# Final output stage: in-place finish in the FFN accumulator, a third buffer for the residual input, and one semaphore for the output stores

A Trainium2 kernel in raw Bass, reviewed for correctness before it was run.

## The reference

~~~python
import numpy as np
import jax
import jax.numpy as jnp
def _softmax(x, axis=-1):
    return jax.nn.softmax(x, axis=axis)
def _gelu(x):
    return jax.nn.gelu(x, approximate=True)
def _silu(x):
    return jax.nn.silu(x)
def _sigmoid(x):
    return jax.nn.sigmoid(x)
def _layernorm(x, axis=-1, eps=1e-05):
    m = jnp.mean(x, axis=axis, keepdims=True)
    v = jnp.var(x, axis=axis, keepdims=True)
    return (x - m) / jnp.sqrt(v + eps)
def _scatter_add(tgt, idx, src, axis=0):
    return tgt.at[idx].add(src)
def _segment_sum(src, seg, n):
    return jax.ops.segment_sum(src, seg, n)
kernel_name = 'mk_recurrent_d1_jaxref_r4_c4e8fe'
def setup_inputs(seed: int=0):
    np.random.seed(seed)
    _w = jnp.asarray
    def _L0_attn_setup():
        import jax, jax.numpy as jnp
        import numpy as np
        B, N, E = (4, 1024, 512)
        H_DIM = 512
        HEADS = 16
        DH = H_DIM // HEADS
        LN_EPS = 1e-05
        def _heads(t):
            b, n, _ = t.shape
            return t.reshape(b, n, HEADS, DH).transpose(0, 2, 1, 3)
        def _layernorm(x, g, b):
            mu = jnp.mean(x, axis=-1, keepdims=True)
            var = jnp.mean(jnp.square(x - mu), axis=-1, keepdims=True)
            return (x - mu) * jax.lax.rsqrt(var + LN_EPS) * g + b
        key = jax.random.key(seed)
        ks = jax.random.split(key, 10)
        s = 1.0 / np.sqrt(E)
        so = 1.0 / np.sqrt(H_DIM)
        return {'x': jax.random.normal(ks[0], (B, N, E), jnp.float32), 'Wqk': jax.random.normal(ks[1], (E, H_DIM), jnp.float32) * s, 'bqk': jnp.zeros((H_DIM,), jnp.float32), 'Wv': jax.random.normal(ks[2], (E, H_DIM), jnp.float32) * s, 'bv': jnp.zeros((H_DIM,), jnp.float32), 'Wu': jax.random.normal(ks[3], (E, H_DIM), jnp.float32) * s, 'bu': jnp.zeros((H_DIM,), jnp.float32), 'Wo': jax.random.normal(ks[4], (H_DIM, E), jnp.float32) * so, 'bo': jnp.zeros((E,), jnp.float32), 'ln_g': jnp.ones((H_DIM,), jnp.float32), 'ln_b': jnp.zeros((H_DIM,), jnp.float32)}
    _L0_attn_in = _L0_attn_setup()
    def _L0_ffn_setup():
        import jax, jax.numpy as jnp
        import numpy as np
        DIM_IN = 512
        DIM_HIDDEN = 2048
        key = jax.random.key(seed)
        k_x, k_g, k_u, k_d = jax.random.split(key, 4)
        s_in = 1.0 / np.sqrt(DIM_IN)
        s_hid = 1.0 / np.sqrt(DIM_HIDDEN)
        x = jax.random.normal(k_x, (4, 512, DIM_IN), dtype=jnp.float32)
        w_gate = jax.random.uniform(k_g, (DIM_HIDDEN, DIM_IN), jnp.float32, -s_in, s_in)
        w_up = jax.random.uniform(k_u, (DIM_HIDDEN, DIM_IN), jnp.float32, -s_in, s_in)
        w_down = jax.random.uniform(k_d, (DIM_IN, DIM_HIDDEN), jnp.float32, -s_hid, s_hid)
        return {'x': x, 'w_gate': w_gate, 'w_up': w_up, 'w_down': w_down}
    _L0_ffn_in = _L0_ffn_setup()
    _d = {'L0_attn_x': _L0_attn_in['x'], 'L0_attn_Wqk': _L0_attn_in['Wqk'], 'L0_attn_bqk': _L0_attn_in['bqk'], 'L0_attn_Wv': _L0_attn_in['Wv'], 'L0_attn_bv': _L0_attn_in['bv'], 'L0_attn_Wu': _L0_attn_in['Wu'], 'L0_attn_bu': _L0_attn_in['bu'], 'L0_attn_Wo': _L0_attn_in['Wo'], 'L0_attn_bo': _L0_attn_in['bo'], 'L0_attn_ln_g': _L0_attn_in['ln_g'], 'L0_attn_ln_b': _L0_attn_in['ln_b'], 'L0_ffn_w_gate': _L0_ffn_in['w_gate'], 'L0_ffn_w_up': _L0_ffn_in['w_up'], 'L0_ffn_w_down': _L0_ffn_in['w_down']}
    _x0 = _d['L0_attn_x']
    _d['L0_attn_x'] = jax.random.normal(jax.random.fold_in(jax.random.key(seed), 1), (1, 2048, 512), dtype=_x0.dtype)
    del _x0
    return _d
def reference(L0_attn_x, L0_attn_Wqk, L0_attn_bqk, L0_attn_Wv, L0_attn_bv, L0_attn_Wu, L0_attn_bu, L0_attn_Wo, L0_attn_bo, L0_attn_ln_g, L0_attn_ln_b, L0_ffn_w_gate, L0_ffn_w_up, L0_ffn_w_down):
    def _L0_attn_ref(x, Wqk, bqk, Wv, bv, Wu, bu, Wo, bo, ln_g, ln_b):
        import jax, jax.numpy as jnp
        import numpy as np
        B, N, E = (4, 1024, 512)
        H_DIM = 512
        HEADS = 16
        DH = H_DIM // HEADS
        LN_EPS = 1e-05
        def _heads(t):
            b, n, _ = t.shape
            return t.reshape(b, n, HEADS, DH).transpose(0, 2, 1, 3)
        def _layernorm(x, g, b):
            mu = jnp.mean(x, axis=-1, keepdims=True)
            var = jnp.mean(jnp.square(x - mu), axis=-1, keepdims=True)
            return (x - mu) * jax.lax.rsqrt(var + LN_EPS) * g + b
        q = x @ Wqk + bqk
        k = x @ Wqk + bqk
        v = jax.nn.silu(x @ Wv + bv)
        u = jax.nn.silu(x @ Wu + bu)
        q = jax.nn.elu(_heads(q))
        kh = jax.nn.elu(_heads(k))
        vh = _heads(v)
        kv = jnp.einsum('bhnd,bhne->bhde', kh, vh)
        out = jnp.einsum('bhnd,bhde->bhne', q, kv)
        out = out.transpose(0, 2, 1, 3).reshape(x.shape[0], x.shape[1], H_DIM)
        out = _layernorm(out, ln_g, ln_b)
        out = u * out
        return out @ Wo + bo
    def _L0_ffn_ref(x, w_gate, w_up, w_down):
        import jax, jax.numpy as jnp
        import numpy as np
        DIM_IN = 512
        DIM_HIDDEN = 2048
        gate = jnp.einsum('bsd,hd->bsh', x, w_gate)
        up = jnp.einsum('bsd,hd->bsh', x, w_up)
        gated = jax.nn.silu(gate) * up
        return jnp.einsum('bsh,dh->bsd', gated, w_down)
    x = L0_attn_x
    xn = _layernorm(x, axis=-1)
    s = _L0_attn_ref(xn, L0_attn_Wqk, L0_attn_bqk, L0_attn_Wv, L0_attn_bv, L0_attn_Wu, L0_attn_bu, L0_attn_Wo, L0_attn_bo, L0_attn_ln_g, L0_attn_ln_b)
    g = _silu(_L0_ffn_ref(xn, L0_ffn_w_gate, L0_ffn_w_up, L0_ffn_w_down))
    x = x + s * g
    return x
_drawn_inputs = setup_inputs
def setup_inputs(seed=0):
    import zlib
    import numpy as np
    out = dict(_drawn_inputs(seed))
    spreads = {'L0_attn_bqk': (0.0, 0.458),
     'L0_attn_bv': (0.0, 0.569),
     'L0_attn_bu': (0.0, 0.8),
     'L0_attn_bo': (0.0, 0.8),
     'L0_attn_ln_g': (1.0, 0.6),
     'L0_attn_ln_b': (0.0, 0.8)}
    factors = {}
    for name, (base, spread) in spreads.items():
        noise = np.random.default_rng([zlib.crc32(name.encode()), seed]).standard_normal(out[name].shape)
        drawn = base * np.exp(spread * noise) if base else spread * noise
        out[name] = jnp.asarray(drawn.astype(out[name].dtype))
    for name, factor in factors.items():
        out[name] = (out[name] * factor).astype(out[name].dtype)
    return out
~~~

## The kernel before

This version passed the check below.

~~~python
from contextlib import ExitStack
import numpy as np
import concourse.bass as bass
from concourse import mybir
from concourse.alu_op_type import AluOpType as ALU
ACT = mybir.ActivationFunctionType
F32 = mybir.dt.float32
F32R = mybir.dt.float32r
P = 128
TILE = 512
EPS = 1e-5
DH = 32
def build(nc, x, xT, wqk, wv, wu, wo, wg, wup, wd, bqk, bu, bo, ln_g, ln_b, bv, outT):
    N, D = x.shape
    NT = N // TILE
    NB = TILE // P
    NK = D // P
    NC = wg.shape[0]
    assert D == TILE and NT == 4 and NB == 4 and NK == 4 and NC % 2 == 0
    W_UNITS = 4 * NK
    C_UNITS = 3
    HALF = P // DH
    ctx = ExitStack()
    with ctx:
        def sb(name, shape, dt=F32):
            return ctx.enter_context(nc.sbuf_tensor(name, shape, dt))
        def sem(name):
            return ctx.enter_context(nc.semaphore(name))
        xn_hi = sb("xn_hi", [P, NK, N], F32R)
        xn_lo = sb("xn_lo", [P, NK, N], F32R)
        kf = sb("kf", [P, NK, N])
        st = sb("st", [P, NK, N])
        region_hi = [sb(f"region{r}_hi", [P, NK, TILE], F32R) for r in range(2)]
        region_lo = [sb(f"region{r}_lo", [P, NK, TILE], F32R) for r in range(2)]
        stage = sb("stage", [P, NK, TILE])
        cur_hi = sb("cur_hi", [P, NK, TILE], F32R)
        cur_lo = sb("cur_lo", [P, NK, TILE], F32R)
        kcur = sb("kcur", [P, NK, TILE])
        nat = sb("nat", [P, NB, TILE])
        tmp = sb("tmp", [P, 2, TILE])
        kvblk = sb("kvblk", [P, NK, P])
        cols = sb("cols", [P, 5, NK])
        ident = sb("ident", [P, P])
        stats = sb("stats", [P, NB, 6])
        mean, mean_sum, mean_dif, dev_sum, var_in, var_out = (
            sb(name, [P, NB]) for name in ("mean", "mean_sum", "mean_dif", "dev_sum", "var_in", "var_out"))
        veps = sb("veps", [P, NB])
        rstd = sb("rstd", [P, NB])
        half = sb("half", [P, NB])
        k_nat = st[:, :, 3 * TILE:4 * TILE]
        v_nat = st[:, :, TILE:2 * TILE]
        bv_all = st[:, 0, 2 * TILE:3 * TILE]
        xt_buffer = (kcur, stage)
        BQK, BU, BO, LNG, LNB = range(5)
        bank = [ctx.enter_context(nc.psum_tensor(f"bank{b}", [P, TILE], F32)) for b in range(8)]
        consts_loaded = sem("consts_loaded")
        x_loaded = [sem(f"x_loaded{b}") for b in range(NB)]
        w_loaded = [sem(f"w_loaded{k}") for k in range(NK)]
        xt_loaded = [sem(f"xt_loaded{i}") for i in range(2)]
        out_stored = [sem(f"out_stored{m}") for m in range(NK)]
        ident_zeroed = sem("ident_zeroed")
        ident_ready = sem("ident_ready")
        half_ready = sem("half_ready")
        w_hi = sem("w_hi")
        w_split = sem("w_split")
        ln_stats = sem("ln_stats")
        ln_halves = sem("ln_halves")
        ln_terms = sem("ln_terms")
        ln_veps = sem("ln_veps")
        ln_rstd = sem("ln_rstd")
        nat_ready = sem("nat_ready")
        xt_ready = sem("xt_ready")
        x_hi = sem("x_hi")
        x_split = sem("x_split")
        xn_kept = sem("xn_kept")
        kt_ready = sem("kt_ready")
        exp_done = sem("exp_done")
        expm1_done = sem("expm1_done")
        kt_done = sem("kt_done")
        v_ready = sem("v_ready")
        v_biased = sem("v_biased")
        v_done = sem("v_done")
        knat_ready = sem("knat_ready")
        knat_done = sem("knat_done")
        kv_ready = sem("kv_ready")
        kv_added = sem("kv_added")
        k_kept = sem("k_kept")
        k_back = sem("k_back")
        f_zeroed = sem("f_zeroed")
        ut_ready = sem("ut_ready")
        ut_done = sem("ut_done")
        o_ready = sem("o_ready")
        zt_ready = sem("zt_ready")
        zg_done = sem("zg_done")
        y_done = sem("y_done")
        y_hi = sem("y_hi")
        y_split = sem("y_split")
        s_ready = sem("s_ready")
        s_done = sem("s_done")
        gate_ready = sem("gate_ready")
        up_ready = sem("up_ready")
        gate_done = sem("gate_done")
        h_done = sem("h_done")
        h_hi = sem("h_hi")
        h_split = sem("h_split")
        f_ready = sem("f_ready")
        sums_taken = sem("sums_taken")
        g_done = sem("g_done")
        sg_done = [sem(f"sg_done{i}") for i in range(2)]
        out_done = [sem(f"out_done{i}") for i in range(2)]
        block = ctx.enter_context(nc.Block())
        def f32(ap):
            return ap.bitcast(F32)
        def wait_alone(eng, semaphore, value):
            eng.wait_ge(ident_ready, 1)
            eng.wait_ge(semaphore, value)
        def cols_of(t):
            return bass.ds(t * TILE, TILE)
        def chunk_units(c):
            return W_UNITS + C_UNITS * c
        def finish_out(eng, t, groups, times, plus):
            for i, m in enumerate(groups):
                eng.wait_ge(g_done, NK * t + m + 1)
                eng.tensor_tensor(nat[:, m, :], nat[:, m, :], st[:, m, cols_of((t + 1) % NT)], ALU.mult)\
                   .then_inc(times, 1)
            eng.wait_ge(xt_loaded[t % 2], 16 * (t // 2 + 1))
            for i, m in enumerate(groups):
                eng.wait_ge(times, len(groups) * t + i + 1)
                eng.tensor_tensor(nat[:, m, :], nat[:, m, :], xt_buffer[t % 2][:, m, :], ALU.add).then_inc(plus, 1)
        @block.sync
        def _(sp):
            def load_x(t, block_of_tile):
                sp.dma_start(nat[:, block_of_tile, :], x[bass.ds(t * TILE + block_of_tile * P, P), :])\
                  .then_inc(x_loaded[block_of_tile], 16)
            def load_w(dram, k):
                sp.dma_start(stage[:, k, :], dram[k, :, :]).then_inc(w_loaded[k], 16)
            def load_chunk(c):
                for u, dram in enumerate((wg, wup, wd)):
                    sp.wait_ge(w_split, chunk_units(c) - C_UNITS + u + 1)
                    sp.dma_start(stage[:, u, :], dram[bass.ds(c, 1), :, :].rearrange("a p n -> p (a n)"))\
                      .then_inc(w_loaded[u], 16)
            for b in range(NB):
                load_x(0, b)
            for k in range(NK):
                load_w(wqk, k)
            for dst, src in ((cols[:, BQK, :], bqk), (cols[:, BU, :], bu), (cols[:, BO, :], bo),
                             (cols[:, LNG, :], ln_g), (cols[:, LNB, :], ln_b), (bv_all, bv.partition_broadcast(P))):
                sp.dma_start(dst, src).then_inc(consts_loaded, 16)
            for k in range(NK):
                sp.wait_ge(w_split, k + 1)
                load_w(wv, k)
            def keep_tile(t):
                sp.wait_ge(x_split, NB * (t + 1))
                sp.dma_start(f32(xn_hi[:, :, cols_of(t)]), f32(cur_hi[:, :, :])).then_inc(xn_kept, 16)
                sp.dma_start(f32(xn_lo[:, :, cols_of(t)]), f32(cur_lo[:, :, :])).then_inc(xn_kept, 16)
            with sp.Fori(0, NT - 1) as t:
                keep_tile(t)
                sp.wait_ge(xt_ready, NB * (t + 1))
                for b in range(NB):
                    load_x(t + 1, b)
            for k in range(NK):
                sp.wait_ge(w_split, NK + k + 1)
                load_w(wu, k)
            keep_tile(NT - 1)
            for k in range(NK):
                sp.wait_ge(w_split, 2 * NK + k + 1)
                load_w(wo, k)
            for u, dram in enumerate((wg, wup, wd)):
                sp.wait_ge(w_split, W_UNITS - NK + u + 1)
                sp.dma_start(stage[:, u, :], dram[0, :, :]).then_inc(w_loaded[u], 16)
            with sp.Fori(0, NT - 1) as s:
                sp.wait_ge(o_ready, NB * (s + 1))
                sp.dma_start(kcur[:, :, :], kf[:, :, cols_of(s)]).then_inc(k_back, 16)
            with sp.Fori(1, NC) as c:
                load_chunk(c)
            sp.wait_ge(o_ready, NB * NT)
            sp.dma_start(xt_buffer[0][:, :, :], xT[:, :, 0:TILE]).then_inc(xt_loaded[0], 16)
            sp.wait_ge(w_split, chunk_units(NC))
            sp.dma_start(xt_buffer[1][:, :, :], xT[:, :, TILE:2 * TILE]).then_inc(xt_loaded[1], 16)
            for t in range(NT):
                for m in (2, 0, 3, 1):
                    sp.wait_ge(out_done[m // 2], NK // 2 * t + m % 2 + 1)
                    sp.dma_start(outT[:, m, t * TILE:(t + 1) * TILE], nat[:, m, :]).then_inc(out_stored[m], 16)
                if t + 2 < NT:
                    sp.dma_start(xt_buffer[t % 2][:, :, :], xT[:, :, (t + 2) * TILE:(t + 3) * TILE])\
                      .then_inc(xt_loaded[t % 2], 16)
            for m in range(NK):
                sp.wait_ge(out_stored[m], 16 * NT)
        @block.gpsimd
        def _(pool):
            def power(n):
                pool.wait_ge(ln_veps, n + 1)
                pool.tensor_tensor(rstd[:, :], veps[:, :], half[:, :], ALU.pow).then_inc(ln_rstd, 1)
            pool.memset(half[:, :], -0.5).then_inc(half_ready, 1)
            pool.memset(ident[:, :], 0.0).then_inc(ident_zeroed, 1)
            pool.wait_ge(ident_zeroed, 1)
            pool.affine_select(out=ident[:, :], in_=ident[:, :], compare_op=ALU.not_equal, fill=1.0,
                               base=0, pattern=[[-1, P]], channel_multiplier=1).then_inc(ident_ready, 1)
            pool.wait_ge(half_ready, 1)
            power(0)
            with pool.Fori(1, 2 * NT - 1) as n:
                power(n)
            pool.wait_ge(k_back, 16 * (NT - 1))
            pool.memset(kf[:, :, :], 0.0).then_inc(f_zeroed, 1)
            power(2 * NT - 1)
            for t in range(NT):
                finish_out(pool, t, range(0, NK // 2), sg_done[0], out_done[0])
        @block.scalar
        def _(act):
            def split_hi(unit, slot, dst, loaded):
                act.wait_ge(w_loaded[slot], loaded)
                act.activation(dst, stage[:, slot, :], ACT.Copy).then_inc(w_hi, 1)
            def split_matrix(j):
                for k in range(NK):
                    split_hi(NK * j + k, k, region_hi[j % 2][:, k, :], 16 * (j + 1))
            def split_chunk_unit(c, r, u):
                split_hi(chunk_units(c) + u, u, region_hi[r][:, u, :], 16 * (c + 5))
            def x_his(t):
                for b in range(NB):
                    act.wait_ge(xt_ready, NB * t + b + 1)
                    if not (isinstance(t, int) and t == 0) and b == 0:
                        act.wait_ge(xn_kept, 32 * t)
                    act.activation(cur_hi[:, :, b * P:(b + 1) * P],
                                   bank[b][:, :].rearrange("p (k n) -> p k n", k=NK), ACT.Copy).then_inc(x_hi, 1)
            def exps(t):
                for m in range(NK):
                    act.wait_ge(kt_ready, NK * t + m + 1)
                    if m >= 2:
                        act.wait_ge(kt_done, NK * t + m - 1)
                    act.activation(tmp[:, m % 2, :], bank[m][:, :], ACT.Exp, bias=cols[:, BQK, m:m + 1])\
                       .then_inc(exp_done, 1)
            def v_silus(t):
                for b in range(NB):
                    act.wait_ge(v_biased, NB * t + b + 1)
                    act.activation(v_nat[:, b, :], v_nat[:, b, :], ACT.Silu).then_inc(v_done, 1)
            def k_nats(t):
                for b in range(NB):
                    act.wait_ge(knat_ready, NB * t + b + 1)
                    act.activation(k_nat[:, b, :], bank[b][:, :], ACT.Copy).then_inc(knat_done, 1)
            split_matrix(0)
            x_his(0)
            act.wait_ge(consts_loaded, 16 * 6)
            split_matrix(1)
            with act.Fori(0, NT - 1) as t:
                exps(t)
                k_nats(t)
                act.dma_start(kf[:, :, cols_of(t)], kcur[:, :, :]).then_inc(k_kept, 16)
                v_silus(t)
                x_his(t + 1)
            exps(NT - 1)
            split_matrix(2)
            k_nats(NT - 1)
            v_silus(NT - 1)
            split_matrix(3)
            def u_silus(s):
                for m in range(NK):
                    wait_alone(act, ut_ready, NK * s + m + 1)
                    act.activation(st[:, m, cols_of(s)], bank[m][:, :], ACT.Silu, bias=cols[:, BU, m:m + 1])\
                       .then_inc(ut_done, 1)
            def s_biases(s, done):
                for m in range(NK):
                    wait_alone(act, s_ready, NK * s + m + 1)
                    act.activation(st[:, m, cols_of(s)], bank[4 + m][:, :], ACT.Identity,
                                   bias=cols[:, BO, m:m + 1]).then_inc(done, 1)
            def y_hi_part(s, m):
                wait_alone(act, y_done, NK * s + m + 1)
                act.activation(cur_hi[:, m, :], st[:, m, cols_of(s)], ACT.Copy).then_inc(y_hi, 1)
            def zg_and_y_hi(s):
                for m in range(NK):
                    act.wait_ge(zt_ready, NK * s + m + 1)
                    act.activation(tmp[:, m % 2, :], bank[4 + m][:, :], ACT.Identity,
                                   bias=cols[:, LNB, m:m + 1], scale=cols[:, LNG, m:m + 1]).then_inc(zg_done, 1)
                    if m >= 1:
                        y_hi_part(s, m - 1)
                y_hi_part(s, NK - 1)
            u_silus(0)
            act.wait_ge(xn_kept, 32 * NT)
            zg_and_y_hi(0)
            with act.Fori(1, NT - 1) as s:
                u_silus(s)
                s_biases(s - 1, s_done)
                zg_and_y_hi(s)
            u_silus(NT - 1)
            for u in range(C_UNITS):
                split_chunk_unit(0, 0, u)
            s_biases(NT - 2, s_done)
            zg_and_y_hi(NT - 1)
            def gate_silu(n, t):
                act.wait_ge(gate_ready, n + 1)
                act.activation(tmp[:, t % 2, :], bank[2 * (t % 2)][:, :], ACT.Silu).then_inc(gate_done, 1)
            def h_hi_part(n, t):
                act.wait_ge(h_done, n + 1)
                act.activation(cur_hi[:, t % 2, :], tmp[:, t % 2, :], ACT.Copy).then_inc(h_hi, 1)
            def c_chunk(c, r):
                last = isinstance(c, int) and c == NC - 1
                for t in range(NT):
                    n, nt = NT * c + t, (t + 1) % NT
                    if not (last and t == NT - 1):
                        gate_silu(n + 1, nt)
                        h_hi_part(n + 1, nt)
                    if not last and t < C_UNITS:
                        split_chunk_unit(c + 1, 1 - r, t)
                    if last:
                        for m in range(NK):
                            act.wait_ge(sums_taken, NK * (n + 1) + m + 1)
                            if t:
                                act.wait_ge(out_stored[m], 16 * t)
                            act.activation(nat[:, m, :], kf[:, m, cols_of(t)], ACT.Silu).then_inc(g_done, 1)
            gate_silu(0, 0)
            act.wait_ge(s_ready, NK * NT)
            h_hi_part(0, 0)
            s_biases(NT - 1, sums_taken)
            with act.Fori(0, NC - 2, 2) as c:
                c_chunk(c, 0)
                c_chunk(c + 1, 1)
            c_chunk(NC - 2, 0)
            c_chunk(NC - 1, 1)
        @block.vector
        def _(dve):
            def split_lo(unit, slot, hi, lo):
                dve.wait_ge(w_hi, unit + 1)
                dve.tensor_tensor(lo, stage[:, slot, :], f32(hi), ALU.subtract).then_inc(w_split, 1)
            def split_matrix(j, units=range(NK)):
                for k in units:
                    split_lo(NK * j + k, k, region_hi[j % 2][:, k, :], region_lo[j % 2][:, k, :])
            def split_chunk_unit(c, r, u):
                split_lo(chunk_units(c) + u, u, region_hi[r][:, u, :], region_lo[r][:, u, :])
            def layernorm(n, source, arrived, meanwhile=None):
                for b in range(NB):
                    arrived(b)
                    dve.bn_stats(stats[:, b, :], source(b)).then_inc(ln_stats, 1)
                mean_e, dev_e, mean_o, dev_o = (stats[:, :, i] for i in (1, 2, 4, 5))
                dve.wait_ge(ln_stats, NB * (n + 1))
                dve.tensor_tensor(mean_sum[:, :], mean_e, mean_o, ALU.add).then_inc(ln_halves, 1)
                dve.tensor_tensor(mean_dif[:, :], mean_e, mean_o, ALU.subtract).then_inc(ln_halves, 1)
                dve.tensor_tensor(dev_sum[:, :], dev_e, dev_o, ALU.add).then_inc(ln_halves, 1)
                dve.wait_ge(ln_halves, 3 * (n + 1))
                dve.tensor_scalar(mean[:, :], mean_sum[:, :], 0.5, None, ALU.mult).then_inc(ln_terms, 1)
                dve.tensor_scalar(var_in[:, :], dev_sum[:, :], 1.0 / D, EPS, ALU.mult, ALU.add).then_inc(ln_terms, 1)
                dve.scalar_tensor_tensor(out=var_out[:, :], in0=mean_dif[:, :], scalar=0.25, in1=mean_dif[:, :],
                                         op0=ALU.mult, op1=ALU.mult).then_inc(ln_terms, 1)
                dve.wait_ge(ln_terms, 3 * (n + 1))
                dve.tensor_tensor(veps[:, :], var_in[:, :], var_out[:, :], ALU.add).then_inc(ln_veps, 1)
                if meanwhile:
                    meanwhile()
                dve.wait_ge(ln_rstd, n + 1)
                for b in range(NB):
                    dve.tensor_scalar(nat[:, b, :], source(b), mean[:, b:b + 1], rstd[:, b:b + 1],
                                      ALU.subtract, ALU.mult).then_inc(nat_ready, 1)
            def layernorm_x(t, meanwhile=None):
                layernorm(t, lambda b: nat[:, b, :], lambda b: dve.wait_ge(x_loaded[b], 16 * (t + 1)), meanwhile)
            def x_los(t):
                for b in range(NB):
                    dve.wait_ge(x_hi, NB * t + b + 1)
                    dve.tensor_tensor(cur_lo[:, :, b * P:(b + 1) * P],
                                      bank[b][:, :].rearrange("p (k n) -> p k n", k=NK),
                                      f32(cur_hi[:, :, b * P:(b + 1) * P]), ALU.subtract).then_inc(x_split, 1)
            def elus(t):
                for m in range(NK):
                    dve.wait_ge(exp_done, NK * t + m + 1)
                    dve.tensor_scalar(tmp[:, m % 2, :], tmp[:, m % 2, :], 1.0, -1.0, ALU.min, ALU.add)\
                       .then_inc(expm1_done, 1)
                    dve.wait_ge(expm1_done, NK * t + m + 1)
                    dve.scalar_tensor_tensor(out=kcur[:, m, :], in0=bank[m][:, :], scalar=cols[:, BQK, m:m + 1],
                                             in1=tmp[:, m % 2, :], op0=ALU.add, op1=ALU.max).then_inc(kt_done, 1)
            def v_biases(t):
                for b in range(NB):
                    dve.wait_ge(v_ready, NB * t + b + 1)
                    dve.tensor_tensor(v_nat[:, b, :], bank[4 + b][:, :], bv_all, ALU.add).then_inc(v_biased, 1)
            def kv_add(t):
                dve.wait_ge(kv_ready, t + 1)
                dve.wait_ge(kv_added, t + 1)
                kv = bank[7][:, :].rearrange("p (m n) -> p m n", m=NK)
                for j in range(HALF):
                    own = slice(j * DH, (j + 1) * DH)
                    add = dve.tensor_tensor(kvblk[own, :, own], kvblk[own, :, own], kv[own, :, own], ALU.add)
                add.then_inc(kv_added, 1)
            dve.memset(kvblk[:, :, :], 0.0).then_inc(kv_added, 1)
            layernorm_x(0, lambda: split_matrix(0, range(0, 2)))
            x_los(0)
            split_matrix(0, range(2, NK))
            dve.wait_ge(consts_loaded, 16 * 6)
            split_matrix(1)
            with dve.Fori(0, NT - 1) as t:
                elus(t)
                layernorm_x(t + 1)
                v_biases(t)
                x_los(t + 1)
                kv_add(t)
                dve.wait_ge(k_kept, 16 * (t + 1))
            elus(NT - 1)
            split_matrix(2)
            v_biases(NT - 1)
            split_matrix(3)
            kv_add(NT - 1)
            def y_product(s, m):
                dve.wait_ge(zg_done, NK * s + m + 1)
                slot = st[:, m, cols_of(s)]
                dve.tensor_tensor(slot, slot, tmp[:, m % 2, :], ALU.mult).then_inc(y_done, 1)
            def y_lo_part(s, m):
                dve.wait_ge(y_hi, NK * s + m + 1)
                dve.tensor_tensor(cur_lo[:, m, :], st[:, m, cols_of(s)], f32(cur_hi[:, m, :]), ALU.subtract)\
                   .then_inc(y_split, 1)
            def b_step(s, first_bank):
                layernorm(NT + s, lambda b: bank[first_bank + b][:, :], lambda b: dve.wait_ge(o_ready, NB * s + b + 1))
                for m in range(NK):
                    y_product(s, m)
                    if m >= 1:
                        y_lo_part(s, m - 1)
                y_lo_part(s, NK - 1)
            b_step(0, 4)
            with dve.Fori(1, NT - 1) as s:
                b_step(s, 0)
            for u in range(C_UNITS):
                split_chunk_unit(0, 0, u)
            b_step(NT - 1, 0)
            def h_product(n, t):
                dve.wait_ge(gate_done, n + 1)
                dve.wait_ge(up_ready, n + 1)
                dve.tensor_tensor(tmp[:, t % 2, :], tmp[:, t % 2, :], bank[2 * (t % 2) + 1][:, :], ALU.mult)\
                   .then_inc(h_done, 1)
            def h_lo_part(n, t):
                dve.wait_ge(h_hi, n + 1)
                dve.tensor_tensor(cur_lo[:, t % 2, :], tmp[:, t % 2, :], f32(cur_hi[:, t % 2, :]), ALU.subtract)\
                   .then_inc(h_split, 1)
            def c_chunk(c, r):
                last = isinstance(c, int) and c == NC - 1
                for t in range(NT):
                    n, nt = NT * c + t, (t + 1) % NT
                    if not (last and t == NT - 1):
                        h_product(n + 1, nt)
                    if not last and t < C_UNITS:
                        split_chunk_unit(c + 1, 1 - r, t)
                    if not (last and t == NT - 1):
                        h_lo_part(n + 1, nt)
                    for m in range(NK):
                        dve.wait_ge(f_ready, NK * n + m + 1)
                        dve.tensor_tensor(kf[:, m, cols_of(t)], kf[:, m, cols_of(t)], bank[4 + m][:, :], ALU.add)\
                           .then_inc(sums_taken, 1)
                    if last:
                        finish_out(dve, t, range(NK // 2, NK), sg_done[1], out_done[1])
            h_product(0, 0)
            h_lo_part(0, 0)
            dve.wait_ge(f_zeroed, 1)
            with dve.Fori(0, NC - 2, 2) as c:
                c_chunk(c, 0)
                c_chunk(c + 1, 1)
            c_chunk(NC - 2, 0)
            c_chunk(NC - 1, 1)
        @block.tensor
        def _(pe):
            def product(out, w, a, first, last):
                pe.matmul(out, w[0], a[0], start=first, stop=False)
                pe.matmul(out, w[0], a[1], start=False, stop=False)
                return pe.matmul(out, w[1], a[0], start=False, stop=last)
            def weight(r, k, m):
                return region_hi[r][:, k, m * P:(m + 1) * P], region_lo[r][:, k, m * P:(m + 1) * P]
            def xn(k, t):
                return xn_hi[:, k, cols_of(t)], xn_lo[:, k, cols_of(t)]
            def current(k, tokens=slice(0, TILE)):
                return cur_hi[:, k, tokens], cur_lo[:, k, tokens]
            def transpose_x(t):
                for b in range(NB):
                    if not (isinstance(t, int) and t == 0):
                        pe.wait_ge(knat_done, NB * (t - 1) + b + 1)
                    pe.wait_ge(nat_ready, NB * t + b + 1)
                    for k in range(NK):
                        last = pe.transpose(bank[b][:, k * P:(k + 1) * P], nat[:, b, k * P:(k + 1) * P], ident[:, :])
                    last.then_inc(xt_ready, 1)
            def project_k(t):
                pe.wait_ge(x_split, NB * (t + 1))
                for m in range(NK):
                    for k in range(NK):
                        if m == 0:
                            pe.wait_ge(w_split, k + 1)
                        last = product(bank[m][:, :], weight(0, k, m), current(k), k == 0, k == NK - 1)
                    last.then_inc(kt_ready, 1)
            def project_v(t, blocks):
                pe.wait_ge(w_split, 2 * NK)
                for b in blocks:
                    if b == NB - 1:
                        pe.wait_ge(kv_added, t + 1)
                    for k in range(NK):
                        last = product(bank[4 + b][:, :], current(k, slice(b * P, (b + 1) * P)),
                                       (region_hi[1][:, k, :], region_lo[1][:, k, :]), k == 0, k == NK - 1)
                    last.then_inc(v_ready, 1)
            def transpose_k(t):
                pe.wait_ge(kt_done, NK * (t + 1))
                for b in range(NB):
                    for m in range(NK):
                        last = pe.transpose(bank[b][:, m * P:(m + 1) * P], kcur[:, m, b * P:(b + 1) * P], ident[:, :])
                    last.then_inc(knat_ready, 1)
            def accumulate_kv(t):
                pe.wait_ge(v_done, NB * (t + 1))
                pe.wait_ge(knat_done, NB * (t + 1))
                for m in range(NK):
                    for b in range(NB):
                        last = pe.matmul(bank[7][:, m * P:(m + 1) * P], k_nat[:, b, m * P:(m + 1) * P],
                                         v_nat[:, b, m * P:(m + 1) * P], start=b == 0, stop=b == NB - 1)
                last.then_inc(kv_ready, 1)
            pe.wait_ge(ident_ready, 1)
            transpose_x(0)
            def k_and_v(t):
                project_k(t)
                project_v(t, range(0, 2))
                transpose_k(t)
                project_v(t, range(2, NB))
            with pe.Fori(0, NT - 1) as t:
                k_and_v(t)
                transpose_x(t + 1)
                accumulate_kv(t)
            k_and_v(NT - 1)
            def project_u(groups, xn_of):
                for m in groups:
                    for k in range(NK):
                        last = product(bank[m][:, :], weight(0, k, m), xn_of(k), k == 0, k == NK - 1)
                    last.then_inc(ut_ready, 1)
            def attend(b, out):
                for m in range(NK):
                    last = pe.matmul(out[:, m * P:(m + 1) * P], kcur[:, m, b * P:(b + 1) * P], kvblk[:, m, :],
                                     start=True, stop=True)
                last.then_inc(o_ready, 1)
            def transpose_z(s):
                pe.wait_ge(nat_ready, NB * (NT + s + 1))
                for m in range(NK):
                    if not (isinstance(s, int) and s == 0):
                        pe.wait_ge(s_done, NK * (s - 1) + m + 1)
                    for b in range(NB):
                        last = pe.transpose(bank[4 + m][:, b * P:(b + 1) * P], nat[:, b, m * P:(m + 1) * P], ident[:, :])
                    last.then_inc(zt_ready, 1)
            def project_s(s):
                for k in range(NK):
                    pe.wait_ge(y_split, NK * s + k + 1)
                    for m in range(NK):
                        if k == 0:
                            pe.wait_ge(zg_done, NK * s + m + 1)
                        last = product(bank[4 + m][:, :], weight(1, k, m), current(k), k == 0, k == NK - 1)
                        if k == NK - 1:
                            last.then_inc(s_ready, 1)
            def b_step(s):
                pe.wait_ge(ut_done, NK * s)
                project_u(range(NK), lambda k: xn(k, s - 1))
                pe.wait_ge(k_back, 16 * s)
                for b in range(NB):
                    pe.wait_ge(ut_done, NK * s + b + 1)
                    attend(b, bank[b])
                project_s(s - 1)
                transpose_z(s)
            pe.wait_ge(w_split, 3 * NK)
            pe.wait_ge(knat_done, NB * NT)
            project_u(range(0, 1), current)
            accumulate_kv(NT - 1)
            project_u(range(1, 2), current)
            pe.wait_ge(kv_added, NT + 1)
            for b in range(NB):
                attend(b, bank[4 + b])
            project_u(range(2, NK), current)
            transpose_z(0)
            pe.wait_ge(xn_kept, 32 * NT)
            pe.wait_ge(w_split, 4 * NK)
            with pe.Fori(1, NT) as s:
                b_step(s)
            def ffn_in(c, r, t):
                for u, sem_of in ((0, gate_ready), (1, up_ready)):
                    if t == 0:
                        pe.wait_ge(w_split, chunk_units(c) + u + 1)
                    for k in range(NK):
                        last = product(bank[2 * (t % 2) + u][:, :],
                                       (region_hi[r][:, u, k * P:(k + 1) * P], region_lo[r][:, u, k * P:(k + 1) * P]),
                                       xn(k, t), k == 0, k == NK - 1)
                    last.then_inc(sem_of, 1)
            def ffn_out(c, r, t):
                n = NT * c + t
                if t == 0:
                    pe.wait_ge(w_split, chunk_units(c) + C_UNITS)
                pe.wait_ge(h_split, n + 1)
                for m in range(NK):
                    pe.wait_ge(sums_taken, NK * n + m + 1)
                    product(bank[4 + m][:, :],
                            (region_hi[r][:, 2, m * P:(m + 1) * P], region_lo[r][:, 2, m * P:(m + 1) * P]),
                            current(t % 2), True, True).then_inc(f_ready, 1)
            def c_chunk(c, r):
                last = isinstance(c, int) and c == NC - 1
                for t in range(NT):
                    if t < NT - 1:
                        ffn_in(c, r, t + 1)
                    elif not last:
                        ffn_in(c + 1, 1 - r, 0)
                    ffn_out(c, r, t)
            ffn_in(0, 0, 0)
            project_s(NT - 1)
            with pe.Fori(0, NC - 2, 2) as c:
                c_chunk(c, 0)
                c_chunk(c + 1, 1)
            c_chunk(NC - 2, 0)
            c_chunk(NC - 1, 1)
def kernel(L0_attn_x, L0_attn_Wqk, L0_attn_bqk, L0_attn_Wv, L0_attn_bv, L0_attn_Wu, L0_attn_bu, L0_attn_Wo,
           L0_attn_bo, L0_attn_ln_g, L0_attn_ln_b, L0_ffn_w_gate, L0_ffn_w_up, L0_ffn_w_down):
    import concourse.bacc as bacc
    from concourse.bass_utils import run_bass_kernel_spmd
    x = np.asarray(L0_attn_x)
    _, n, d = x.shape
    nk, nc_ = d // P, L0_ffn_w_gate.shape[0] // P
    def by_group(v):
        return np.ascontiguousarray(np.asarray(v).reshape(nk, P).T)
    def rows(w):
        return np.ascontiguousarray(np.asarray(w).reshape(nk, P, -1))
    def chunks_in(w):
        w = np.asarray(w).reshape(nc_, P, nk, P)
        return np.ascontiguousarray(w.transpose(0, 3, 2, 1)).reshape(nc_, P, nk * P)
    arrays = {
        "x": np.ascontiguousarray(x[0]),
        "xT": np.ascontiguousarray(x[0].T.reshape(nk, P, n).transpose(1, 0, 2)),
        "wqk": rows(L0_attn_Wqk), "wv": rows(L0_attn_Wv), "wu": rows(L0_attn_Wu), "wo": rows(L0_attn_Wo),
        "wg": chunks_in(L0_ffn_w_gate), "wup": chunks_in(L0_ffn_w_up),
        "wd": np.ascontiguousarray(np.asarray(L0_ffn_w_down).T).reshape(nc_, P, d),
        "bqk": by_group(L0_attn_bqk), "bu": by_group(L0_attn_bu), "bo": by_group(L0_attn_bo),
        "ln_g": by_group(L0_attn_ln_g), "ln_b": by_group(L0_attn_ln_b),
        "bv": np.ascontiguousarray(np.asarray(L0_attn_bv)),
    }
    nc = bacc.Bacc("TRN2", target_bir_lowering=False, num_devices=1)
    args = {name: nc.dram_tensor(f"in_{name}", a.shape, mybir.dt.from_np(a.dtype), kind="ExternalInput").ap()
            for name, a in arrays.items()}
    outT = nc.dram_tensor("outT", (P, nk, n), F32, kind="ExternalOutput").ap()
    build(nc, **args, outT=outT)
    r = run_bass_kernel_spmd(nc, [{f"in_{name}": a for name, a in arrays.items()}], core_ids=[0])
    got = r.results[0]["outT"]
    return np.ascontiguousarray(got.transpose(2, 1, 0)).reshape(1, n, d)
~~~

## The change

The tail of the kernel computes `x + s * silu(f)` for each token tile and stores it transposed. The new version applies SiLU, the product and the residual add in place in `kf`, where the FFN sums already lie, so ScalarE no longer waits for earlier output stores before it can go on. That frees `nat`, which becomes a third buffer for the residual input. Three of the four `xT` tiles can then be loaded before the tail begins, and the output stores share one semaphore.

~~~diff
--- before.py
+++ after.py
@@ -49,16 +49,16 @@
         half = sb("half", [P, NB])
         k_nat = st[:, :, 3 * TILE:4 * TILE]
         v_nat = st[:, :, TILE:2 * TILE]
         bv_all = st[:, 0, 2 * TILE:3 * TILE]
-        xt_buffer = (kcur, stage)
+        xt_buffer = (kcur, stage, nat)
         BQK, BU, BO, LNG, LNB = range(5)
         bank = [ctx.enter_context(nc.psum_tensor(f"bank{b}", [P, TILE], F32)) for b in range(8)]
         consts_loaded = sem("consts_loaded")
         x_loaded = [sem(f"x_loaded{b}") for b in range(NB)]
         w_loaded = [sem(f"w_loaded{k}") for k in range(NK)]
-        xt_loaded = [sem(f"xt_loaded{i}") for i in range(2)]
-        out_stored = [sem(f"out_stored{m}") for m in range(NK)]
+        xt_loaded = [sem(f"xt_loaded{i}") for i in range(3)]
+        out_stored = sem("out_stored")
         ident_zeroed = sem("ident_zeroed")
         ident_ready = sem("ident_ready")
         half_ready = sem("half_ready")
         w_hi = sem("w_hi")
@@ -120,14 +120,15 @@
             return W_UNITS + C_UNITS * c
         def finish_out(eng, t, groups, times, plus):
             for i, m in enumerate(groups):
                 eng.wait_ge(g_done, NK * t + m + 1)
-                eng.tensor_tensor(nat[:, m, :], nat[:, m, :], st[:, m, cols_of((t + 1) % NT)], ALU.mult)\
+                eng.tensor_tensor(kf[:, m, cols_of(t)], kf[:, m, cols_of(t)], st[:, m, cols_of((t + 1) % NT)], ALU.mult)\
                    .then_inc(times, 1)
-            eng.wait_ge(xt_loaded[t % 2], 16 * (t // 2 + 1))
+            eng.wait_ge(xt_loaded[t % 3], 16 * (t // 3 + 1))
             for i, m in enumerate(groups):
                 eng.wait_ge(times, len(groups) * t + i + 1)
-                eng.tensor_tensor(nat[:, m, :], nat[:, m, :], xt_buffer[t % 2][:, m, :], ALU.add).then_inc(plus, 1)
+                eng.tensor_tensor(kf[:, m, cols_of(t)], kf[:, m, cols_of(t)], xt_buffer[t % 3][:, m, :], ALU.add)\
+                   .then_inc(plus, 1)
         @block.sync
         def _(sp):
             def load_x(t, block_of_tile):
                 sp.dma_start(nat[:, block_of_tile, :], x[bass.ds(t * TILE + block_of_tile * P, P), :])\
@@ -172,21 +173,24 @@
                 sp.wait_ge(o_ready, NB * (s + 1))
                 sp.dma_start(kcur[:, :, :], kf[:, :, cols_of(s)]).then_inc(k_back, 16)
             with sp.Fori(1, NC) as c:
                 load_chunk(c)
+            def load_xt(t):
+                sp.dma_start(xt_buffer[t % 3][:, :, :], xT[:, :, t * TILE:(t + 1) * TILE]).then_inc(xt_loaded[t % 3], 16)
             sp.wait_ge(o_ready, NB * NT)
-            sp.dma_start(xt_buffer[0][:, :, :], xT[:, :, 0:TILE]).then_inc(xt_loaded[0], 16)
+            load_xt(0)
             sp.wait_ge(w_split, chunk_units(NC))
-            sp.dma_start(xt_buffer[1][:, :, :], xT[:, :, TILE:2 * TILE]).then_inc(xt_loaded[1], 16)
+            load_xt(1)
+            sp.wait_ge(zt_ready, NK * NT)
+            load_xt(2)
             for t in range(NT):
                 for m in (2, 0, 3, 1):
                     sp.wait_ge(out_done[m // 2], NK // 2 * t + m % 2 + 1)
-                    sp.dma_start(outT[:, m, t * TILE:(t + 1) * TILE], nat[:, m, :]).then_inc(out_stored[m], 16)
-                if t + 2 < NT:
-                    sp.dma_start(xt_buffer[t % 2][:, :, :], xT[:, :, (t + 2) * TILE:(t + 3) * TILE])\
-                      .then_inc(xt_loaded[t % 2], 16)
-            for m in range(NK):
-                sp.wait_ge(out_stored[m], 16 * NT)
+                    sp.dma_start(outT[:, m, t * TILE:(t + 1) * TILE], kf[:, m, t * TILE:(t + 1) * TILE])\
+                      .then_inc(out_stored, 16)
+                if t + 3 < NT:
+                    load_xt(t + 3)
+            sp.wait_ge(out_stored, 16 * NK * NT)
         @block.gpsimd
         def _(pool):
             def power(n):
                 pool.wait_ge(ln_veps, n + 1)
@@ -302,11 +306,9 @@
                         split_chunk_unit(c + 1, 1 - r, t)
                     if last:
                         for m in range(NK):
                             act.wait_ge(sums_taken, NK * (n + 1) + m + 1)
-                            if t:
-                                act.wait_ge(out_stored[m], 16 * t)
-                            act.activation(nat[:, m, :], kf[:, m, cols_of(t)], ACT.Silu).then_inc(g_done, 1)
+                            act.activation(kf[:, m, cols_of(t)], kf[:, m, cols_of(t)], ACT.Silu).then_inc(g_done, 1)
             gate_silu(0, 0)
             act.wait_ge(s_ready, NK * NT)
             h_hi_part(0, 0)
             s_biases(NT - 1, sums_taken)
~~~

## The check

The check is the build for the chip, then a run in the instruction-level simulator with its race detector on. The run must end, and the outputs must be finite and agree with the reference within bounds. The ways it can end:

A. it passes
B. a data race: two accesses to the same memory (SBUF, PSUM or DRAM) that nothing orders, a PSUM bank conflict among them
C. a semaphore race: a wait that different increments can meet, or an increment or clear that is not ordered with a wait and can change what the wait sees
D. deadlock or hang: instructions wait on each other for ever, whether the build finds the cycle, the simulator stops, or the run times out
E. NaN or inf turns up in an output or on the way
F. wrong values: finite, but they differ from the reference by more than the check allows
G. a read of memory that was never written or still holds another tile's data, or an access out of bounds
H. the build refuses the kernel: no space, an operand or instruction that the hardware rules do not allow, or a check of the builder such as low-precision accumulation
I. the chip stops the program with an error

## The review, before the run

**`nat` as a DMA target.** This is the newest hazard and deserves the least trust.
- The last writers of `nat` are the vector `tensor_scalar` calls in `layernorm(NT + s, ...)`. The last readers are the PE transposes in `transpose_z`.
- SP waits `sp.wait_ge(zt_ready, NK * NT)`, which is 16. `transpose_z(0)` runs once and the loop `pe.Fori(1, NT)` runs it for s = 1..3, with four increments each. That makes exactly 16, so the wait covers the last read.
- PE itself waited `nat_ready` at 4·(4+3+1) = 32, so the vector writes are ordered transitively.
- The early `load_x` DMAs were waited for by the vector engine through `x_loaded`.
- Apart from `load_xt(2)` and the tile 2 adds that read it as `xt_buffer[2]`, nothing else touches `nat` afterwards, because the work of `finish_out` and the ScalarE SiLU now lies in `kf`. Closed.

**`kf` in place.** For tile t and group m in the last chunk there is one chain.
- The vector add increments `sums_taken`.
- ScalarE waits `NK * (n + 1) + m + 1`. The four leading counts come from `s_biases(NT - 1, sums_taken)`. They precede the vector's counts, because its first sum follows `h_product(1, 1)`, which needs a `gate_silu` that ScalarE issues after those biases.
- ScalarE writes and increments `g_done`. GpSimd (m = 0, 1) or VectorE (m = 2, 3) waits `NK * t + m + 1`, multiplies, waits on `times` at 2t+i+1, and adds.
- SP waits `out_done[m // 2]` at 2t + m%2 + 1 and stores.
- Each (m, t) slice is contiguous within a partition and is not written again after its store. Sums for t+1 touch other columns. No reuse wait is needed.

**The removed ScalarE wait on `out_stored`.** It protected only the rewriting of `nat`.
- `tmp` and `cur_hi` do not depend on it. `ffn_in(n)` follows `ffn_out(n-2)` in PE order, and that one waits `h_split`. The earlier chunks never had the wait.
- `g_done` may now run further ahead. It has a single in-order producer and monotonic waits, so this is harmless.

**`kcur`, buffer 0.**
- `load_xt(0)` follows `o_ready` at 16, after the last `attend`, as before.
- `load_xt(3)` is the only reload (`t + 3 < NT` holds only at t = 0). It comes after SP has seen both `out_done` semaphores at 2, so both engines have finished reading tile 0.
- Tile 3 waits `16 * (3 // 3 + 1)` = 32. The second DMA cannot help meet the wait for 16, because it is issued after that wait has passed.

**`stage`, buffer 1.** It is loaded after `w_split` reaches `chunk_units(NC)`. That is the last low-part read, and each one follows its high-part read. Unchanged.

**Other counts.**
- `xt_loaded[1]` and `xt_loaded[2]` each get 16 once and are waited at 16.
- `out_stored` takes 16 stores of 16 and is waited once at 16·4·4 = 256. Only the full total meets it, as with `consts_loaded`. Values above 256 were already in use: `w_loaded` reaches 320 and `sums_taken` is waited at 260.
- The number of semaphores falls by two. No use of `out_stored[m]` remains.

**Deadlock.** All three first loads depend only on PE and vector work that precedes the tail. The tile 3 load depends on tile 0's results, and both engines produce those before they reach tile 3. No cycle.

**Shapes and layout.** `nat` is `[P, NB, TILE]` with NB = NK = 4, which matches the `xT` slice. Everything here is fp32. All operands start at partition 0, so no vector op has its SBUF inputs in different quadrants. GpSimd touches SBUF only.

**Values.** Tile t pairs `kf` column t with `st` column (t+1)%4, because the attention phase handled the last tile first. The `xT` tile is tile t, in buffer `t % 3`. The formula is still `silu(f) * s + x`, so the numerics do not change.

Chances: A 94%, B 2%, C 1%, D 1%, E 0.3%, F 1%, G 0.3%, H 0.3%, I 0.1%.
Forecast: A.

## The result

The version passed the check.

## Which parts matter

Each of these was run through the same check:

- the change without its part at lines 59 to 60 (from `xt_loaded = [sem(f"xt_loaded{i}") for i in range(2)]`) of the kernel before: was refused by the build ("IndexError: list index out of range /   line 627, in kernel: build(nc, **args, outT=outT) /   line 131, in build: @block.sync")

## Why

The check passed with the race detector on. Each new use of memory in the tail has an order that can be read off the code.

**`nat` as the third residual buffer.**
- Its last readers are the transposes in `transpose_z`. They increment `zt_ready` four times for s = 0 and four times in each trip s = 1..3 of `pe.Fori(1, NT)`, which makes 16.
- SP waits `sp.wait_ge(zt_ready, NK * NT)`, also 16, before `load_xt(2)`.
- The same order follows a second way. SP has already waited `w_split` at `chunk_units(NC)` = 64. VectorE reaches that count after its last `y_product`, which waits `zg_done`, which ScalarE raises only after waiting `zt_ready`.
- Moving `load_xt(2)` ahead of these two lines alone would not break it, since `load_chunk(2)` already waits `w_split` at 20, a count that VectorE also reaches after that `y_product`. The slip that would break it is to issue the load before the `load_chunk` loop and without the `zt_ready` wait. The DMA could then overwrite normalised rows that PE still has to transpose (not run).

**`kf` in place.**
- Each slice (m, t) passes through one chain: the VectorE sum raises `sums_taken`, the ScalarE SiLU raises `g_done`, the product raises `times`, the add raises `out_done`, and SP stores.
- The SiLU waits `NK * (n + 1) + m + 1`. The extra four come from `s_biases(NT - 1, sums_taken)`. For the last group (m = 3) of the last tile in the last of 16 chunks the wait is 4·64 + 4 = 260, which equals 4 biases plus 256 sums.
- A count short by one would let the SiLU run before the last sum of its slice (not run).
- No slice is written after its store is issued. That is why the ScalarE waits on `out_stored[m]` could go. With `nat` still as the work buffer, dropping them would have let the next tile's SiLU overwrite data being stored (not run).

**`kcur` reloaded for tile 3.**
- This is the only residual buffer that the tail fills twice.
- SP issues `load_xt(3)` after its four waits for t = 0, which take both `out_done` semaphores to 2. Both engines have then finished their adds from `kcur`.
- Tile 0 waits `xt_loaded[0]` at 16 and tile 3 waits it at 32. The second DMA is issued after the first wait has been met on both engines, so it cannot help to meet it.
- Issuing the reload before those four waits would have raced with the adds (not run).

**One semaphore for all stores.** Sixteen stores add 16 each, and the only wait is `sp.wait_ge(out_stored, 16 * NK * NT)`, the full 256. A wait for part of that total could have been met by different sets of stores (not run).

**Progress.** Once SP is in its last loop, the load for tile 3 waits only for tile 0's results. Both engines produce these before they wait for tile 3.

**The run with a part left out.** With the old lines for `xt_loaded` and `out_stored`, the build stops with "IndexError: list index out of range" inside `@block.sync`. This fits `xt_loaded[t % 3]` reaching index 2 in a list of two. It shows that `xt_loaded` had to grow with the third buffer, and it says nothing about the order of accesses.

**Not settled.** No run removes a wait, so none shows which waits are needed. By the code, the `zt_ready` wait is redundant. The time gained is not shown.

## On a chip

No run on a chip is shown, so real timing and any gain in speed are open. The single store semaphore should carry over: the Trainium skill, "DMA: Bandwidth & Descriptors", says that a DMA's engines finish independently and that only the full count means the data has landed, and the code waits only for the full 256.

## The review in hindsight

The forecast was right. It was decided by following every `kf` slice from `sums_taken` to its store and finding that it "is not written again after its store". This closed the removed ScalarE waits, and the counts of 16 for `zt_ready` and 256 for `out_stored` settled `nat` and the final wait.

The review's case for `nat` was right, though its ranking of risk is open to question. It gave `nat` the least trust and rested it on the `zt_ready` wait alone. The line `sp.wait_ge(w_split, chunk_units(NC))` before it already orders the load after the last transpose, through `zg_done` and VectorE's program order. The second fill of `kcur` by `load_xt(3)` was the more exposed place, since only the `out_done` waits just before it protect that buffer. The review did check it, with the right counts.

## What to carry to other kernels

When a work buffer is moved so that waits can be dropped, name what each dropped wait protected and show that no later write reaches those bytes. When the freed buffer becomes a DMA target, count the increments of its last reader over every loop trip against the wait before the load. When a ring of buffers grows, a semaphore list that is indexed like the ring must grow with it: here the old list of two stopped the build. Before several DMAs share one semaphore, check that every wait on it is for the full total of all its increments, or that the DMAs which the wait does not count cannot help to meet it, for example because they are issued only after it has been met.
